# Delta-rule phase: outer head loop unrolled on the scalar and vector engines, convolution tap loading moved into the steps and given its own semaphore

A Trainium2 kernel in raw Bass, reviewed for correctness before it was run.

## The reference

~~~python
import numpy as np
import jax
import jax.numpy as jnp
def _softmax(x, axis=-1):
    return jax.nn.softmax(x, axis=axis)
def _gelu(x):
    return jax.nn.gelu(x, approximate=True)
def _silu(x):
    return jax.nn.silu(x)
def _sigmoid(x):
    return jax.nn.sigmoid(x)
def _layernorm(x, axis=-1, eps=1e-05):
    m = jnp.mean(x, axis=axis, keepdims=True)
    v = jnp.var(x, axis=axis, keepdims=True)
    return (x - m) / jnp.sqrt(v + eps)
def _scatter_add(tgt, idx, src, axis=0):
    return tgt.at[idx].add(src)
def _segment_sum(src, seg, n):
    return jax.ops.segment_sum(src, seg, n)
kernel_name = 'mk_decoder_preln_d1_seqx_r4_6318ef'
def setup_inputs(seed: int=0):
    np.random.seed(seed)
    _w = jnp.asarray
    def _rec_inputs():
        import jax
        import jax.numpy as jnp
        _rk = jax.random.key(seed)
        x = 7.22e-05 + 1 * jax.random.normal(jax.random.fold_in(_rk, 1), (8, 256, 512), jnp.float32)
        _lenS = 256 - jax.random.randint(jax.random.fold_in(_rk, 7), (8,), 0, max(1, 256 // 4) + 1, jnp.int32)
        _lenS2 = 256 - jax.random.randint(jax.random.fold_in(_rk, 8), (8,), 0, max(1, 256 // 4) + 1, jnp.int32)
        _ctx_512P = jax.random.normal(jax.random.fold_in(_rk, 11), (8, 16, 128), jnp.float32)
        _ctx_512c = jax.random.dirichlet(jax.random.fold_in(_rk, 511), 0.3 * jnp.ones((16,), jnp.float32), (8, 256))
        _ctx_512t = jnp.einsum('bsk,bkd->bsd', _ctx_512c, _ctx_512P)
        _ctx_512t = _ctx_512t * jax.lax.rsqrt(jnp.mean(jnp.square(_ctx_512t)) + 1e-12) * 0.953939
        ctx_512 = -0.000514642 + 1.00011 * (_ctx_512t + 0.3 * jax.random.normal(jax.random.fold_in(_rk, 611), (8, 256, 128), jnp.float32))
        return (x, ctx_512)
    x, ctx_512 = _rec_inputs()
    def _L0_attn_setup():
        import jax, jax.numpy as jnp
        import numpy as np
        from jax import lax
        B, T, D = (2, 256, 512)
        HK, HV = (8, 16)
        DK, DV = (128, 128)
        KW = 4
        EPS = 1e-06
        KEY_DIM = HK * DK
        VALUE_DIM = HV * DV
        CONV_DIM = 2 * KEY_DIM + VALUE_DIM
        def _causal_conv_silu(x, w):
            k = w.shape[1]
            xp = jnp.pad(x, ((0, 0), (0, 0), (k - 1, 0)))
            y = sum((w[:, j][None, :, None] * xp[:, :, j:j + x.shape[2]] for j in range(k)))
            return jax.nn.silu(y)
        def _l2norm(x):
            return x * lax.rsqrt(jnp.sum(x * x, -1, keepdims=True) + 1e-06)
        key = jax.random.key(seed)
        ks = jax.random.split(key, 9)
        w = lambda k, shape, s=0.02: jax.random.normal(k, shape, jnp.float32) * s
        return {'hidden_states': jax.random.normal(ks[0], (B, T, D), jnp.float32), 'W_qkv': w(ks[1], (D, CONV_DIM)), 'W_z': w(ks[2], (D, VALUE_DIM)), 'W_b': w(ks[3], (D, HV)), 'W_a': w(ks[4], (D, HV)), 'conv_w': w(ks[5], (CONV_DIM, KW), 0.5), 'dt_bias': jnp.ones((HV,), jnp.float32), 'A_log': jnp.log(jax.random.uniform(ks[6], (HV,), jnp.float32, 0.001, 16.0)), 'norm_weight': jnp.ones((DV,), jnp.float32), 'W_out': w(ks[7], (VALUE_DIM, D))}
    _L0_attn_all = _L0_attn_setup()
    _L0_attn_in = {k: v for k, v in _L0_attn_all.items() if k in ('W_qkv', 'W_z', 'W_b', 'W_a', 'conv_w', 'dt_bias', 'A_log', 'norm_weight', 'W_out')}
    del _L0_attn_all
    def _L0_xattn_setup():
        import jax, jax.numpy as jnp
        import numpy as np
        import math
        D_MODEL = 512
        N_HEADS = 16
        N_GROUPS = 4
        HEADS_PER_GROUP = N_HEADS // N_GROUPS
        HEAD_DIM = D_MODEL // N_HEADS
        B, S = (2, 512)
        key = jax.random.key(seed)
        k1, k2, k3, k4, k5 = jax.random.split(key, 5)
        q = jax.random.normal(k1, (B, S, D_MODEL), dtype=jnp.float32)
        k = jax.random.normal(k2, (B, S, N_GROUPS * HEAD_DIM), dtype=jnp.float32)
        v = jax.random.normal(k3, (B, S, N_GROUPS * HEAD_DIM), dtype=jnp.float32)
        lim = 1.0 / math.sqrt(D_MODEL)
        Wc = jax.random.uniform(k4, (D_MODEL, D_MODEL), minval=-lim, maxval=lim, dtype=jnp.float32)
        bc = jax.random.uniform(k5, (D_MODEL,), minval=-lim, maxval=lim, dtype=jnp.float32)
        return {'q': q, 'k': k, 'v': v, 'Wc': Wc, 'bc': bc}
    _L0_xattn_all = _L0_xattn_setup()
    _L0_xattn_in = {k: v for k, v in _L0_xattn_all.items() if k in ('Wc', 'bc')}
    del _L0_xattn_all
    def _L0_ffn_setup():
        import jax, jax.numpy as jnp
        import numpy as np
        BLOCK = 32
        SCALE_EMAX = 127.0
        def _quantize_elem(x, ebits, mfrac, max_norm):
            ax = jnp.abs(x)
            priv = jnp.floor(jnp.log2(jnp.where(ax == 0, 1.0, ax)))
            min_exp = float(-2 ** (ebits - 1) + 2)
            priv = jnp.maximum(priv, min_exp)
            scale = jnp.exp2(priv - mfrac)
            q = jnp.round(x / scale) * scale
            return jnp.clip(q, -max_norm, max_norm)
        def _quantize_mx(x, ebits, mfrac, emax_elem, max_norm):
            shp = x.shape
            xb = x.reshape(shp[:-1] + (shp[-1] // BLOCK, BLOCK))
            amax = jnp.max(jnp.abs(xb), axis=-1, keepdims=True)
            sexp = jnp.floor(jnp.log2(jnp.where(amax == 0, 1.0, amax))) - emax_elem
            sexp = jnp.clip(sexp, -SCALE_EMAX, SCALE_EMAX)
            scale = jnp.exp2(sexp)
            q = _quantize_elem(xb / scale, ebits, mfrac, max_norm) * scale
            return q.reshape(shp)
        def _q_act(x):
            return _quantize_mx(x, 2, 3.0, 2.0, 7.5)
        def _q_w(w):
            return _quantize_mx(w, 2, 1.0, 2.0, 6.0)
        def _mx_linear(x, w):
            return jnp.einsum('bsh,oh->bso', _q_act(x), _q_w(w))
        key = jax.random.key(seed)
        k1, k2, k3, k4 = jax.random.split(key, 4)
        B, S, H, I = (1, 1024, 512, 2048)
        x = jax.random.normal(k1, (B, S, H), dtype=jnp.float32)
        w_gate = jax.random.normal(k2, (I, H), dtype=jnp.float32) * 0.02
        w_up = jax.random.normal(k3, (I, H), dtype=jnp.float32) * 0.02
        w_down = jax.random.normal(k4, (H, I), dtype=jnp.float32) * 0.02
        return {'x': x, 'w_gate': w_gate, 'w_up': w_up, 'w_down': w_down}
    _L0_ffn_all = _L0_ffn_setup()
    _L0_ffn_in = {k: v for k, v in _L0_ffn_all.items() if k in ('w_gate', 'w_up', 'w_down')}
    del _L0_ffn_all
    return {'x': x, 'ctx_512': ctx_512, 'L0_attn_W_qkv': _L0_attn_in['W_qkv'], 'L0_attn_W_z': _L0_attn_in['W_z'], 'L0_attn_W_b': _L0_attn_in['W_b'], 'L0_attn_W_a': _L0_attn_in['W_a'], 'L0_attn_conv_w': _L0_attn_in['conv_w'], 'L0_attn_dt_bias': _L0_attn_in['dt_bias'], 'L0_attn_A_log': _L0_attn_in['A_log'], 'L0_attn_norm_weight': _L0_attn_in['norm_weight'], 'L0_attn_W_out': _L0_attn_in['W_out'], 'L0_xattn_Wc': _L0_xattn_in['Wc'], 'L0_xattn_bc': _L0_xattn_in['bc'], 'L0_ffn_w_gate': _L0_ffn_in['w_gate'], 'L0_ffn_w_up': _L0_ffn_in['w_up'], 'L0_ffn_w_down': _L0_ffn_in['w_down']}
def reference(x, ctx_512, L0_attn_W_qkv, L0_attn_W_z, L0_attn_W_b, L0_attn_W_a, L0_attn_conv_w, L0_attn_dt_bias, L0_attn_A_log, L0_attn_norm_weight, L0_attn_W_out, L0_xattn_Wc, L0_xattn_bc, L0_ffn_w_gate, L0_ffn_w_up, L0_ffn_w_down):
    import jax
    import jax.numpy as jnp
    def _L0_attn_ref(hidden_states, W_qkv, W_z, W_b, W_a, conv_w, dt_bias, A_log, norm_weight, W_out):
        import jax, jax.numpy as jnp
        import numpy as np
        from jax import lax
        B, T, D = (2, 256, 512)
        HK, HV = (8, 16)
        DK, DV = (128, 128)
        KW = 4
        EPS = 1e-06
        KEY_DIM = HK * DK
        VALUE_DIM = HV * DV
        CONV_DIM = 2 * KEY_DIM + VALUE_DIM
        def _causal_conv_silu(x, w):
            k = w.shape[1]
            xp = jnp.pad(x, ((0, 0), (0, 0), (k - 1, 0)))
            y = sum((w[:, j][None, :, None] * xp[:, :, j:j + x.shape[2]] for j in range(k)))
            return jax.nn.silu(y)
        def _l2norm(x):
            return x * lax.rsqrt(jnp.sum(x * x, -1, keepdims=True) + 1e-06)
        Bb, Tt, _ = hidden_states.shape
        mixed = hidden_states @ W_qkv
        mixed = _causal_conv_silu(mixed.transpose(0, 2, 1), conv_w).transpose(0, 2, 1)
        q, k, v = jnp.split(mixed, [KEY_DIM, 2 * KEY_DIM], axis=-1)
        q = q.reshape(Bb, Tt, HK, DK)
        k = k.reshape(Bb, Tt, HK, DK)
        v = v.reshape(Bb, Tt, HV, DV)
        z = (hidden_states @ W_z).reshape(Bb, Tt, HV, DV)
        beta = jax.nn.sigmoid(hidden_states @ W_b)
        g = -jnp.exp(A_log) * jax.nn.softplus(hidden_states @ W_a + dt_bias)
        rep = HV // HK
        q = jnp.repeat(q, rep, axis=2)
        k = jnp.repeat(k, rep, axis=2)
        q = _l2norm(q) * DK ** (-0.5)
        k = _l2norm(k)
        qs = q.transpose(1, 0, 2, 3)
        ks = k.transpose(1, 0, 2, 3)
        vs = v.transpose(1, 0, 2, 3)
        gs = g.transpose(1, 0, 2)
        bs = beta.transpose(1, 0, 2)
        def step(S, inp):
            qt, kt, vt, gt, bt = inp
            S = S * jnp.exp(gt)[..., None, None]
            v_adj = (vt - jnp.einsum('bhk,bhkv->bhv', kt, S)) * bt[..., None]
            S = S + kt[..., None] * v_adj[..., None, :]
            o = jnp.einsum('bhk,bhkv->bhv', qt, S)
            return (S, o)
        S0 = jnp.zeros((Bb, HV, DK, DV), jnp.float32)
        _, o = lax.scan(step, S0, (qs, ks, vs, gs, bs))
        o = o.transpose(1, 0, 2, 3)
        var = jnp.mean(o * o, -1, keepdims=True)
        o = o * lax.rsqrt(var + EPS) * norm_weight
        o = o * jax.nn.silu(z)
        return o.reshape(Bb, Tt, VALUE_DIM) @ W_out
    def _L0_xattn_ref(q, k, v, Wc, bc):
        import jax, jax.numpy as jnp
        import numpy as np
        import math
        D_MODEL = 512
        N_HEADS = 16
        N_GROUPS = 4
        HEADS_PER_GROUP = N_HEADS // N_GROUPS
        HEAD_DIM = D_MODEL // N_HEADS
        B, S = (2, 512)
        b, s, _ = q.shape
        qh = q.reshape(b, s, N_GROUPS, HEADS_PER_GROUP, HEAD_DIM).transpose(0, 2, 3, 1, 4)
        kh = k.reshape(b, s, N_GROUPS, HEAD_DIM).transpose(0, 2, 1, 3)
        vh = v.reshape(b, s, N_GROUPS, HEAD_DIM).transpose(0, 2, 1, 3)
        scale = 1.0 / math.sqrt(HEAD_DIM)
        scores = jnp.einsum('bghsd,bgtd->bghst', qh, kh) * scale
        probs = jax.nn.softmax(scores, axis=-1)
        out = jnp.einsum('bghst,bgtd->bghsd', probs, vh)
        out = out.transpose(0, 3, 1, 2, 4).reshape(b, s, D_MODEL)
        return out @ Wc.T + bc
    def _L0_ffn_ref(x, w_gate, w_up, w_down):
        import jax, jax.numpy as jnp
        import numpy as np
        BLOCK = 32
        SCALE_EMAX = 127.0
        def _quantize_elem(x, ebits, mfrac, max_norm):
            ax = jnp.abs(x)
            priv = jnp.floor(jnp.log2(jnp.where(ax == 0, 1.0, ax)))
            min_exp = float(-2 ** (ebits - 1) + 2)
            priv = jnp.maximum(priv, min_exp)
            scale = jnp.exp2(priv - mfrac)
            q = jnp.round(x / scale) * scale
            return jnp.clip(q, -max_norm, max_norm)
        def _quantize_mx(x, ebits, mfrac, emax_elem, max_norm):
            shp = x.shape
            xb = x.reshape(shp[:-1] + (shp[-1] // BLOCK, BLOCK))
            amax = jnp.max(jnp.abs(xb), axis=-1, keepdims=True)
            sexp = jnp.floor(jnp.log2(jnp.where(amax == 0, 1.0, amax))) - emax_elem
            sexp = jnp.clip(sexp, -SCALE_EMAX, SCALE_EMAX)
            scale = jnp.exp2(sexp)
            q = _quantize_elem(xb / scale, ebits, mfrac, max_norm) * scale
            return q.reshape(shp)
        def _q_act(x):
            return _quantize_mx(x, 2, 3.0, 2.0, 7.5)
        def _q_w(w):
            return _quantize_mx(w, 2, 1.0, 2.0, 6.0)
        def _mx_linear(x, w):
            return jnp.einsum('bsh,oh->bso', _q_act(x), _q_w(w))
        gate = _mx_linear(x, w_gate)
        up = _mx_linear(x, w_up)
        inter = jax.nn.silu(gate) * up
        return _mx_linear(inter, w_down)
    x = x + _L0_attn_ref(_layernorm(x, axis=-1), L0_attn_W_qkv, L0_attn_W_z, L0_attn_W_b, L0_attn_W_a, L0_attn_conv_w, L0_attn_dt_bias, L0_attn_A_log, L0_attn_norm_weight, L0_attn_W_out)
    x = x + _L0_xattn_ref(_layernorm(x, axis=-1), ctx_512, ctx_512, L0_xattn_Wc, L0_xattn_bc)
    x = x + _L0_ffn_ref(_layernorm(x, axis=-1), L0_ffn_w_gate, L0_ffn_w_up, L0_ffn_w_down)
    return x
_drawn_inputs = setup_inputs
def setup_inputs(seed=0):
    import zlib
    import numpy as np
    out = dict(_drawn_inputs(seed))
    spreads = {'L0_attn_dt_bias': (1.0, 0.6), 'L0_attn_norm_weight': (1.0, 0.6)}
    factors = {'L0_attn_W_b': 3.786, 'L0_attn_W_a': 8.0, 'L0_attn_A_log': 8.0}
    for name, (base, spread) in spreads.items():
        noise = np.random.default_rng([zlib.crc32(name.encode()), seed]).standard_normal(out[name].shape)
        drawn = base * np.exp(spread * noise) if base else spread * noise
        out[name] = jnp.asarray(drawn.astype(out[name].dtype))
    for name, factor in factors.items():
        out[name] = (out[name] * factor).astype(out[name].dtype)
    return out
~~~

## The kernel before

This version passed the check below.

Parts that the change does not touch are left out, as marked.

~~~python
from contextlib import ExitStack
import concourse.bass as bass
from concourse import mybir
F32 = mybir.dt.float32
F32R = mybir.dt.float32r
F16 = mybir.dt.float16
BF16 = mybir.dt.bfloat16
F8 = mybir.dt.float8e4
I32 = mybir.dt.int32
ALU = mybir.AluOpType
ACT = mybir.ActivationFunctionType
AX_X = mybir.AxisListType.X
P = 128
B, T, D = 8, 256, 512
KT = D // P
TT = B * T // P
HK, HV, DK = 8, 16, 128
PAIRS = B // 2
STEPS = HK * PAIRS
W_COLS = 6 * P
TAPS = 4
LEVELS = 6
H = P // 2
HALVES = (slice(0, H), slice(H, P))
LN_EPS = 1e-5
EPS = 1e-6
MAX_DECAY = 1e4
# ... lines 28 to 39 left out
def prepare(nc, ctx, ident, neg_half, x, W_b, W_a, conv_w, dt_bias, A_log, norm_weight):
    sh = Shared()
    def keep(name, shape, dt):
        return ctx.enter_context(nc.sbuf_tensor(name, shape, dt))
# ... lines 44 to 57 left out
    with ExitStack() as st:
        def sb(name, shape, dt):
            return st.enter_context(nc.sbuf_tensor(name, shape, dt))
        def ps(name, shape, dt):
            return st.enter_context(nc.psum_tensor(name, shape, dt))
        def sem(name):
            return st.enter_context(nc.semaphore(name))
# ... lines 65 to 102 left out
        R = TT // 2
        BEFORE = 2
        with nc.Block() as block:
            @block.sync
            def _(sp):
                def load(i, k):
                    sp.dma_start(x_sb[:, bass.ds(2 * i + k, 1), :], x.rearrange("b (k p) d -> p (b k) d", p=P)[
                        :, bass.ds(2 * i + k, 1), :]).then_inc(x_in[k], 16)
                for k in range(2):
                    load(0, k)
# ... lines 113 to 267 left out
            def _(pe):
# ... lines 269 to 286 left out
                pe.wait_ge(small_in, 32)
                with pe.Fori(1, R // 2) as j:
                    for odd in range(2):
                        transposes(2 * j + odd - 1)
# ... lines 291 to 304 left out
            def _(act):
# ... lines 306 to 311 left out
                def copy_gates(i, odd):
                    act.wait_ge(ba_ps, i + 1 + BEFORE)
                    act.activation(ba_t[:, bass.ds(2 * i, 2), :], ps_bat[odd][:, :, :], ACT.Copy).then_inc(ba_done, 1)
                act.sem_inc(ba_done, BEFORE)
                copy_turned(0, 0)
                with act.Fori(1, R // 2) as j:
                    for odd in range(2):
                        copy_turned(2 * j + odd - 1, 1 - odd)
# ... lines 320 to 337 left out
def delta_rule(nc, sh, W_qkv, W_z, out_t):
    with ExitStack() as st:
        def sb(name, shape, dt):
            return st.enter_context(nc.sbuf_tensor(name, shape, dt))
        def sem(name):
            return st.enter_context(nc.semaphore(name))
        N2 = 2 * T
        S = range(2)
        TILES = W_COLS // P
        RAW = 3
        CONVS = 4 * (TAPS - 1)
        FIRST = 1
        LATE = 4
        w_raw = [sb(f"w_raw{i}", [P, KT, P], F32) for i in range(RAW)]
        w_hi = sb("w_hi", [P, KT, W_COLS], F32R)
        w_lo = sb("w_lo", [P, KT, W_COLS], F32R)
        taps = sb("taps", [P, 4, TAPS], F32)
        conv_in = sb("conv_in", [P, 4, 2, T + TAPS - 1], F32)
        qkv = sb("qkv", [P, 4, N2], F32)
# ... lines 357 to 385 left out
        v_r = [sb(f"v_r{s}", [P, 2, P], F32R) for s in S]
        resid = v_r
        v = [sb(f"v{s}", [P, 4, P], F32) for s in S]
        w = [sb(f"w{s}", [P, 4, P], F32) for s in S]
        o = [sb(f"o{s}", [P, 4, P], F32) for s in S]
        w_decayed, o_off = kk_diag, qk_diag
        o_out = [sb(f"o_out{s}", [P, 2, T], F32) for s in S]
        o_ss = [sb(f"o_ss{s}", [P, 4], F32) for s in S]
        o_var = [sb(f"o_var{s}", [P, 4], F32) for s in S]
        o_scale = [sb(f"o_scale{s}", [P, 4], F32) for s in S]
        proj = [st.enter_context(nc.psum_tensor(f"proj{i}", [P, N2], F32)) for i in range(2)]
        bank_a = [st.enter_context(nc.psum_tensor(f"bank_a{s}", [P, 4, P], F32)) for s in S]
        bank_b = [st.enter_context(nc.psum_tensor(f"bank_b{s}", [P, 4, P], F32)) for s in S]
        bank_c = [st.enter_context(nc.psum_tensor(f"bank_c{s}", [P, 4, P], F32)) for s in S]
        w_in = [sem(f"w_in{i}") for i in range(RAW)]
        w_hi_done, w_lo_done = sem("w_hi_done"), sem("w_lo_done")
        proj_ps = sem("proj_ps")
        proj_ev = sem("proj_ev")
        conv = sem("conv")
        th_done, silu_done = sem("th_done"), sem("silu_done")
        sq_done, ss_ps, ss_done, len_done = sem("sq_done"), sem("ss_ps"), sem("ss_done"), sem("len_done")
        inv_done, eps_done = sem("inv_done"), sem("eps_done")
        z_th_done, z_done = sem("z_th_done"), sem("z_done")
        gate_done, cols_done = sem("gate_done"), sem("cols_done")
        def two(name):
            return [sem(f"{name}{s}") for s in S]
        def folded(bank):
            return bank[:, 0:2, :].rearrange("p a (h c) -> p (a h) c", h=2)
        kk_ps, qk_ps, d_ps, mask_done = two("kk_ps"), two("qk_ps"), two("d_ps"), two("mask_done")
        kk_done, qk_done, kk_off_done, qk_off_done = two("kk_done"), two("qk_done"), two("kk_off_done"), two("qk_off_done")
        decay_done, a_done, half_done, ia_done = two("decay_done"), two("a_done"), two("half_done"), two("ia_done")
        low_done, quarter_go = two("low_done"), sem("quarter_go")
        v_ps, v_done, x0_done, t0_ps = two("v_ps"), two("v_done"), two("x0_done"), two("t0_ps")
        r_ps, r_done, x_ps, x_done, t_ps, t_done = (two("r_ps"), two("r_done"), two("x_ps"), two("x_done"), two("t_ps"),
                                                    two("t_done"))
        w_ps, w0_done, aw_ps, res_done, w_done = two("w_ps"), two("w0_done"), two("aw_ps"), two("res_done"), two("w_done")
        wd_done, yz_ps, v2_done, vr_done, off_done = (two("wd_done"), two("yz_ps"), two("v2_done"), two("vr_done"),
# ... lines 423 to 425 left out
        with nc.Block() as zero:
            @zero.sync
            def _(sp):
                for j in range(RAW):
                    sp.dma_start(w_raw[j][:, :, :], W_qkv.rearrange("(k p) c -> p k c", p=P)[
                        :, :, HK * DK * j:HK * DK * j + P]).then_inc(w_in[j], 16)
                for s in S:
                    sp.sem_inc(out_dma[s], 16 * FIRST)
            @zero.tensor
            def _(pe):
                pe.sem_inc(ss_ps, FIRST)
            @zero.scalar
            def _(act):
                for s in S:
                    act.sem_inc(o0_done[s], FIRST)
                act.sem_inc(z_th_done, FIRST)
            @zero.gpsimd
            def _(pool):
# ... lines 444 to 450 left out
                for done in (z_done, len_done, *ia_done):
                    pool.sem_inc(done, FIRST)
            @zero.vector
            def _(dve):
# ... lines 455 to 461 left out
                dve.memset(g_cols[:, :, :], 0.0)
                for done in (conv, *o1_done, *res_done):
                    dve.sem_inc(done, FIRST)
        with nc.Block() as block:
            @block.sync
            def _(sp):
                def load_tile(g, ahead, to, j):
                    src, width, at = ((W_qkv, P, 0), (W_qkv, P, HK * DK), (W_qkv, 2 * P, 2 * HK * DK),
                                      (W_qkv, 2 * P, 2 * HK * DK + P), (W_z, 2 * P, 0), (W_z, 2 * P, P))[j]
                    columns = src.rearrange("(k p) c -> p k c", p=P)[:, :, bass.ds(width * g + width * ahead + at, P)]
                    if j >= RAW or not (isinstance(to, int) and to == 0):
                        sp.wait_ge(w_lo_done, TILES * to + j - RAW + 1)
                    sp.dma_start(w_raw[j % RAW][:, :, :], columns).then_inc(w_in[j % RAW], 16)
                def store(n):
                    for s in S:
                        sp.wait_ge(out_done[s], n + 1)
                        sp.dma_start(out_t[bass.ds(n, 1), s, :, :].rearrange("a p c -> p (a c)"),
                                     o_out[s][:, :, :].rearrange("p e t -> p (e t)")).then_inc(out_dma[s], 16)
                def key_head(g, ahead):
                    for j in range(RAW):
                        load_tile(g, ahead, g + 1, j)
                    with sp.Fori(0, PAIRS) as p:
                        store(PAIRS * g + p)
                    for j in range(RAW, TILES):
                        load_tile(g, ahead, g + 1, j)
                for j in range(RAW, TILES):
                    load_tile(0, 0, 0, j)
                with sp.Fori(0, HK - 1) as g:
                    key_head(g, 1)
                key_head(HK - 1, 0)
                for n in (STEPS, STEPS + 1):
                    store(n)
                for s in S:
                    sp.wait_ge(out_dma[s], 16 * (STEPS + 2 + FIRST))
            @block.tensor
            def _(pe):
                def project(n, g, p, first, last):
                    tok = bass.ds(N2 * p, N2)
                    for part in range(first, last):
                        j, k = part // KT, part % KT
# ... lines 502 to 516 left out
                def decay_sums(n, squares_read):
                    if squares_read is not None:
                        pe.wait_ge(ss_done, squares_read)
                    for s in S:
                        if s == 1 and squares_read is not None:
                            pe.wait_ge(proj_ev, TILES * n)
                        pe.wait_ge(mask_done[s], n + 1)
# ... lines 524 to 526 left out
                def scores(n):
                    k = qkv[:, 1, :]
                    blocks = [(slice(T * s, T * s + P), slice(T * s + P, T * s + T), slice(T * s, T * s + T)) for s in S]
                    for s in S:
                        b0, b1, both = blocks[s]
                        pe.wait_ge(o0_done[s], n + FIRST)
                        pe.matmul(bank_a[s][:, 0:2, :], k[:, b0], k[:, both], start=True, stop=True)
                        pe.matmul(bank_a[s][:, 2, :], k[:, b1], k[:, b1], start=True, stop=True).then_inc(kk_ps[s], 1)
                    for s in S:
                        b0, b1, both = blocks[s]
                        pe.wait_ge(res_done[s], 2 * n + FIRST)
                        pe.matmul(bank_b[s][:, 0:2, :], k[:, b0], qkv[:, 0, both], start=True, stop=True)
                        pe.matmul(bank_b[s][:, 2, :], k[:, b1], qkv[:, 0, b1], start=True,
# ... lines 540 to 549 left out
                def first_inverse(n, s):
                    pe.wait_ge(x0_done[s], n + 1)
                    pe.wait_ge(o1_done[s], n + FIRST)
                    pe.sem_inc(quarter_go, 1)
                    for hb in range(4):
# ... lines 555 to 607 left out
                def residual(n, k, s):
                    pe.wait_ge(w0_done[s], 2 * n + k + 1)
                    if k == 0:
                        pe.wait_ge(ia_done[s], n + 1 + FIRST)
                    else:
                        pe.wait_ge(off_done[s], n + 1)
# ... lines 614 to 617 left out
                def correct(n, k, s):
                    pe.wait_ge(res_done[s], 2 * n + k + 1 + FIRST)
                    for e in range(2):
                        last = pe.matmul(bank_c[s][:, e, :], inv_r[s][:, 2 * k + e, :], resid[s][:, e, :],
# ... lines 622 to 652 left out
                def step(n, g, p):
                    projects = p is not None
                    def parts(first, last):
                        if projects:
# ... lines 657 to 702 left out
                decay_sums(0, None)
                with pe.Fori(0, HK) as g:
                    with pe.Fori(0, PAIRS) as p:
                        step(PAIRS * g + p, g, p)
                step(STEPS, None, None)
                to_channels(STEPS + 1, False)
            @block.scalar
            def _(act):
                def tile_copy(n, j):
                    act.wait_ge(proj_ps, TILES * n + j + 1)
                    src = proj[j % 2][:, :]
                    if j < 4:
                        by_batch = src.rearrange("p (b t) -> p b t", b=2)
                        act.wait_ge(conv, CONVS * n + FIRST)
                        act.activation(conv_in[:, j, :, TAPS - 1:], by_batch, ACT.Copy)
                        act.wait_ge(*((qk_ps[1], n + 1) if j < 2 else (v_ps[1], n + 1)))
                        act.activation(qkv[:, j, :].rearrange("p (b t) -> p b t", b=2), by_batch, ACT.Copy,
                                       scale=taps[:, j, TAPS - 1:]).then_inc(proj_ev, 1)
                    else:
                        act.wait_ge(z_done, n + 1 + FIRST)
                        act.activation(z_raw[:, j - 4, :], src, ACT.Copy).then_inc(proj_ev, 1)
                def split(g, j):
                    act.wait_ge(w_in[j % RAW], 16 * (TILES // RAW * g + j // RAW + 1))
                    act.activation(w_hi[:, :, P * j:P * j + P], w_raw[j % RAW][:, :, :], ACT.Copy).then_inc(w_hi_done, 1)
                def mask_gates(n, copied):
                    for s in S:
                        if copied is not None:
                            act.wait_ge(cols_done, copied)
                            act.wait_ge(d_ps[s], copied)
                        for i in range(2):
                            for hb in range(4):
                                last = act.activation(g_mask[s][:, i, hb, :], sh.mask_ge[:, :], ACT.Copy,
                                                      scale=g_cols[:, s, 4 * i + hb:4 * i + hb + 1])
                        last.then_inc(mask_done[s], 1)
                def squares(n):
                    for s in S:
                        act.wait_ge(o0_done[s], n + FIRST)
                        act.wait_ge(o1_done[s], n + FIRST)
                        for hb in range(4):
                            last = act.activation(squared[s][:, hb, :], o[s][:, hb, :], ACT.Square,
                                                  accum_out=o_ss[s][:, hb:hb + 1])
                        last.then_inc(oss_done[s], 1)
                def step(n, project, this_g, next_g):
                    for s in S:
                        act.wait_ge(d_ps[s], n + 1)
                        act.activation(decay[s][:, :, :], proj[s][:, :].rearrange("p (h t) -> p h t", h=4),
                                       ACT.Exp).then_inc(decay_done[s], 1)
                    act.wait_ge(conv, CONVS * n + FIRST)
                    act.wait_ge(ss_ps, n + FIRST)
                    act.activation(th[:, :, :], qkv[:, 2:4, :], ACT.Tanh).then_inc(th_done, 1)
                    squares(n)
                    for s in S:
                        act.wait_ge(kk_done[s], n + 1)
                        act.activation(kk_off[s][:, :], bank_a[s][:, 1, :], ACT.Copy).then_inc(kk_off_done[s], 1)
                    def inverse_turned(s):
                        act.wait_ge(t0_ps[s], n + 1)
                        act.activation(inv[s][:, :, :].rearrange("p h c -> p (h c)"),
                                       bank_c[s][:, 0, :].bitcast(F16), ACT.Copy).then_inc(t_done[s], 1)
                    def value_copies(s):
                        act.wait_ge(len_done, n + FIRST)
                        act.wait_ge(v_ps[s], n + 1)
                        act.activation(v_r[s][:, :, :], bank_a[s][:, 0:2, :], ACT.Copy, scale=k_len[:, 2 * s:2 * s + 1])
                        for k in range(2):
                            last = act.activation(v[s][:, 2 * k:2 * k + 2, :], bank_a[s][:, 2 * k:2 * k + 2, :], ACT.Copy,
                                                  scale=k_len[:, 2 * s + k:2 * s + k + 1])
                        last.then_inc(v_done[s], 1)
                    inverse_turned(0)
# ... lines 770 to 777 left out
                    for l in range(LEVELS):
# ... lines 779 to 793 left out
                        if project:
                            if l in (0, 3):
                                tile_copy(n, 1 + l // 2)
                            if l == 3:
                                act.wait_ge(conv, CONVS * n + CONVS // 2 + FIRST)
                                act.wait_ge(silu_done, 3 * n + 1)
                                act.activation(th[:, :, :], qkv[:, 0:2, :], ACT.Tanh).then_inc(th_done, 1)
                            if l == 5:
                                tile_copy(n, 3)
                            if this_g is not None and l in (0, 1):
                                split(this_g, 4 + l)
                            if next_g is not None and l in (1, 2, 5):
                                split(next_g, l - 1 if l < 5 else 2)
                        if l == 1:
                            for s in S:
# ... lines 809 to 816 left out
                    if project:
# ... lines 818 to 820 left out
                        mask_gates(n + 1, n + 1)
                        if next_g is not None:
                            split(next_g, 3)
                    for s in S:
                        act.wait_ge(v2_done[s], n + 1)
                        act.activation(v_r[s][:, :, :], v[s][:, 2:4, :], ACT.Copy).then_inc(vr_done[s], 1)
                    for s in S:
                        for e in range(2):
                            last = act.activation(o_off[s][:, e, :], bank_b[s][:, 2 + e, :], ACT.Copy,
                                                  scale=gate_off[:, s, e:e + 1])
                        last.then_inc(off_done[s], 1)
                    w_copy(1)
                    if project:
                        tile_copy(n, 5)
                        act.wait_ge(proj_ev, TILES * n + TILES)
                        act.activation(z_th[:, :, :], z_raw[:, :, :], ACT.Tanh, scale=0.5).then_inc(z_th_done, 1)
                    for s in S:
                        act.wait_ge(o_ps[s], 2 * n + 1)
                        act.activation(o[s][:, 0:2, :], bank_a[s][:, 0:2, :], ACT.Copy).then_inc(o0_done[s], 1)
                for j in range(LATE):
                    split(0, j)
                mask_gates(0, None)
                with act.Fori(0, HK) as g:
                    step(PAIRS * g, True, g, None)
                    with act.Fori(1, PAIRS - 1) as p:
                        step(PAIRS * g + p, True, None, None)
                    step(PAIRS * g + PAIRS - 1, True, None, g + 1)
                step(STEPS, False, None, None)
                squares(STEPS + 1)
            @block.vector
            def _(dve):
                def tap(n, j, k):
                    at = 2 * k + j if j < 2 else CONVS // 4 * j + k
                    out = qkv[:, j, :].rearrange("p (b t) -> p b t", b=2)
                    if k == 0:
                        dve.wait_ge(proj_ev, TILES * n + j + 1)
                    else:
                        dve.wait_ge(conv, CONVS * n + (at - 1 if j < 2 else at) + FIRST)
                    dve.scalar_tensor_tensor(out=out, in0=conv_in[:, j, :, k:k + T], scalar=taps[:, j, k:k + 1], in1=out,
                                             op0=ALU.mult, op1=ALU.add).then_inc(conv, 1)
                def silu(n, i):
                    tiles, places = (slice(2, 4), slice(0, 2)) if i == 0 else (slice(i - 1, i), slice(i - 1, i))
                    dve.wait_ge(th_done, 2 * n + (1 if i == 0 else 2))
                    dve.scalar_tensor_tensor(out=qkv[:, tiles, :], in0=th[:, places, :], scalar=1.0, in1=qkv[:, tiles, :],
                                             op0=ALU.add, op1=ALU.mult).then_inc(silu_done, 1)
# ... lines 866 to 877 left out
                def gated(n):
                    for s in S:
                        dve.wait_ge(ot_ps[s], n + 1)
                        dve.wait_ge(z_done, n + FIRST)
                        dve.wait_ge(out_dma[s], 16 * (n + FIRST))
                        dve.scalar_tensor_tensor(out=o_out[s][:, :, :], in0=proj[s][:, :].rearrange("p (e t) -> p e t", e=2),
                                                 scalar=sh.norm_half[:, 0:1], in1=z_silu[:, :, T * s:T * s + T],
                                                 op0=ALU.mult, op1=ALU.mult).then_inc(out_done[s], 1)
                def z_gate(n):
                    dve.wait_ge(z_th_done, n + FIRST)
                    for s in S:
                        dve.wait_ge(out_done[s], n + 1)
                    dve.scalar_tensor_tensor(out=z_silu[:, :, :], in0=z_th[:, :, :], scalar=1.0, in1=z_raw[:, :, :],
                                             op0=ALU.add, op1=ALU.mult).then_inc(z_done, 1)
                def key_gate(n):
                    dve.wait_ge(ss_done, n)
                    dve.reciprocal(k_inv[:, :], sumsq[:, 4:8]).then_inc(inv_done, 1)
                    dve.wait_ge(inv_done, n)
                    dve.tensor_tensor(gate[:, :, :].rearrange("p s (k e) -> p s k e", k=2),
                                      sh.gates[:, bass.ds(2 * n, 2), 0:4].rearrange("p s (k e) -> p s k e", k=2),
                                      bcast(k_inv[:, :].rearrange("p (s k) -> p s k", k=2), 3, 2),
                                      ALU.mult).then_inc(gate_done, 1)
                def off_gate(n):
                    for s in S:
                        dve.wait_ge(off_done[s], n)
                        dve.wait_ge(ovar[s], n)
                    dve.tensor_copy(gate_off[:, :, 0:2], sh.gates[:, bass.ds(2 * n, 2), 4:6])
                    dve.tensor_tensor(gate_off[:, :, 2:4], sh.gates[:, bass.ds(2 * n, 2), 6:8],
                                      bcast(k_inv[:, :].rearrange("p (s k) -> p s k", k=2)[:, :, 0], 2, 2),
                                      ALU.mult).then_inc(gate_done, 1)
                    dve.tensor_copy(q_eps_last[:, :], q_eps[:, :]).then_inc(eps_done, 1)
                    dve.wait_ge(eps_done, 2 * n - 1)
                    dve.tensor_scalar(q_eps[:, :], sumsq[:, 0:4], float(DK) * EPS, None, ALU.mult).then_inc(eps_done, 1)
                def step(n, project, this_g, next_g):
                    if project:
                        dve.wait_ge(mask_done[1], n + 1)
                        dve.tensor_copy(g_cols[:, :, :], sh.gates[:, bass.ds(2 * n + 2, 2), 8:16]).then_inc(cols_done, 1)
                    for s in S:
                        dve.wait_ge(kk_ps[s], n + 1)
                        dve.tensor_tensor(kk_diag[s][:, :, :], bank_a[s][:, 0:3:2, :], bcast(sh.mask_gt[:, :], 1, 2),
                                          ALU.mult).then_inc(kk_done[s], 1)
                        dve.wait_ge(decay_done[s], n + 1)
                        dve.wait_ge(kk_done[s], n + 1)
                        dve.wait_ge(ia_done[s], n + FIRST)
                        for hb in range(4):
                            last = dve.scalar_tensor_tensor(out=a_t[s][:, hb, :], in0=decay[s][:, hb, :],
                                                            scalar=gate[:, s, hb:hb + 1], in1=kk_diag[s][:, hb // 2, :],
                                                            op0=ALU.mult, op1=ALU.mult)
                        last.then_inc(a_done[s], 1)
                        dve.wait_ge(a_done[s], n + 1)
                        for rows in HALVES:
                            last = dve.tensor_tensor(a_half[s][rows, :, :], a_t[s][rows, :, rows],
# ... lines 930 to 947 left out
                    for l in range(LEVELS):
# ... lines 949 to 973 left out
                        if l == 4:
                            z_gate(n)
                        if this_g is not None and l in (0, 1):
                            split(4 + l, TILES * this_g + 5 + l)
                        if next_g is not None and l in (2, 3):
                            split(l - 2, TILES * next_g + l - 1)
                    def take_residual(k):
                        for s in S:
# ... lines 982 to 994 left out
                    v_tap(2, 1)
                    if next_g is not None:
                        split(2, TILES * next_g + 3)
                    for s in S:
                        add_correction(0, s)
# ... lines 1000 to 1004 left out
                    if project:
                        dve.wait_ge(ss_ps, n + 1 + FIRST)
                        dve.tensor_scalar(sumsq[:, :], proj[0][:, 0:8], EPS, None, ALU.add).then_inc(ss_done, 1)
                    v_tap(2, 2)
                    for s in S:
                        dve.wait_ge(yz_ps[s], n + 1)
                        for e in range(2):
                            last = dve.scalar_tensor_tensor(out=v[s][:, 2 + e, :], in0=bank_b[s][:, e, :],
                                                            scalar=gate_off[:, s, e:e + 1], in1=v[s][:, 2 + e, :],
                                                            op0=ALU.mult, op1=ALU.add)
                        last.then_inc(v2_done[s], 1)
                    v_tap(3, 0)
                    if next_g is not None:
                        split(3, TILES * next_g + 4)
                    if project:
                        key_gate(n + 1)
                    take_residual(1)
                    v_tap(3, 1)
                    for s in S:
                        add_correction(1, s)
                    v_tap(3, 2)
                    if project:
                        off_gate(n + 1)
                    for s in S:
                        dve.wait_ge(o_ps[s], 2 * n + 2)
                        dve.wait_ge(off_done[s], n + 1)
                        dve.tensor_tensor(o[s][:, 2:4, :], bank_c[s][:, 0:2, :], o_off[s][:, :, :],
                                          ALU.subtract).then_inc(o1_done[s], 1)
                for j in range(LATE):
                    split(j, j + 1)
                with dve.Fori(0, HK) as g:
                    dve.wait_ge(conv, CONVS * PAIRS * g + FIRST)
                    by_kind = sh.conv_half[:, 0:2 * HK, :].rearrange("p (a h) j -> p a h j", a=2)
                    dve.tensor_copy(taps[:, 0:2, :], by_kind[:, :, bass.ds(g, 1), :].rearrange("p a h j -> p a (h j)"))
                    dve.tensor_copy(taps[:, 2:4, :], sh.conv_half[:, bass.ds(2 * HK + 2 * g, 2), :])
                    dve.drain()
                    step(PAIRS * g, True, g, None)
                    with dve.Fori(1, PAIRS - 1) as p:
                        step(PAIRS * g + p, True, None, None)
                    step(PAIRS * g + PAIRS - 1, True, None, g + 1)
                step(STEPS, False, None, None)
                for s in S:
                    dve.wait_ge(ovar[s], STEPS + 1)
                dve.wait_ge(eps_done, 2 * STEPS)
                dve.tensor_copy(q_eps_last[:, :], q_eps[:, :]).then_inc(eps_done, 1)
                dve.wait_ge(eps_done, 2 * STEPS + 1)
                variances(STEPS + 1)
                gated(STEPS + 1)
            @block.gpsimd
            def _(pool):
                def normalise(n):
                    for s in S:
                        pool.wait_ge(ovar[s], n + 1)
                        pool.tensor_tensor(o_scale[s][:, :], o_var[s][:, :], sh.neg_half[:, 0:4], ALU.pow).then_inc(opow[s], 1)
                    for s in S:
                        pool.wait_ge(opow[s], n + 1)
                        pool.tensor_tensor(o[s][:, :, :], o[s][:, :, :], bcast(o_scale[s][:, :], 2, P),
                                           ALU.mult).then_inc(on_done[s], 1)
                def step(n, project):
# ... lines 1064 to 1068 left out
                    if project:
# ... lines 1070 to 1072 left out
                        pool.tensor_tensor(k_len[:, :], sumsq[:, 4:8], pos_half[:, :], ALU.pow).then_inc(len_done, 1)
                with pool.Fori(0, HK) as g:
                    with pool.Fori(0, PAIRS) as p:
                        step(PAIRS * g + p, True)
                step(STEPS, False)
                normalise(STEPS + 1)
        clear_semaphores(nc, w_in[0], out_dma[1])
def attend(nc, ident, neg_half, x, ctx_in, out_t, W_out, Wc, bc, w_gate, w_up, w_down, x2_dram, xq_dram, wq_dram):
    HEADS, GROUPS, HD = 16, 4, 32
    PER = HEADS // GROUPS
    SCALE = float(HD) ** -0.5
    KO = HV
    KE = KO // 2
    U = range(2)
    E = range(2)
    QB = 32
    NB = D // QB
    EXP = 0x7F800000
    RAW = 3
    CHUNKS = 6
    with ExitStack() as st:
        def sb(name, shape, dt):
            return st.enter_context(nc.sbuf_tensor(name, shape, dt))
        def sem(name):
            return st.enter_context(nc.semaphore(name))
# ... lines 1098 to 1146 left out
        WP = KO // 2
        wc_raw = [probs_t[u][:, :, :, :].rearrange("p o j t -> p o (j t)") for u in U]
        wc_t = x2
        ps_s = [[st.enter_context(nc.psum_tensor(f"ps_s{u}{i}", [P, 2 * T], F32)) for i in range(2)] for u in U]
        ps_v = [st.enter_context(nc.psum_tensor(f"ps_v{u}", [P, KT, P], F32)) for u in U]
        ps_y = st.enter_context(nc.psum_tensor("ps_y", [P, D], F32))
        ps_t = st.enter_context(nc.psum_tensor("ps_c", [P, D], F32))
# ... lines 1154 to 1180 left out
        with nc.Block() as block:
            @block.sync
            def _(sp):
                def load_outputs(b, u, e):
                    sp.wait_ge(o_lo_done[e], 2 * b + u)
                    sp.dma_start(o_raw[e][:, :, :],
                                 o_by_batch[bass.ds(b, 1), e, :, :, u * P:u * P + P].rearrange("a d g t -> (a d) g t")
                                 ).then_inc(o_in[e], 16)
                def load_x(b, u):
                    sp.wait_ge(x1_done[u], b)
                    sp.dma_start(x_in[u][:, :], x[bass.ds(b, 1), u * P:u * P + P, :].rearrange("a t d -> (a t) d")
                                 ).then_inc(x_dma[u], 16)
                def load_context(b):
                    sp.wait_ge(rep_done, b)
                    sp.dma_start(ctx_k[:, :, :], ctx_in[bass.ds(b, 1), :, :].rearrange("a (k t) c -> t (a k) c", t=P)
                                 ).then_inc(ctx_k_in, 16)
                def load_values(b):
                    for u in U:
                        sp.wait_ge(pv_ps[u], GROUPS * b)
                    sp.dma_start(ctx_v[:, :, :], ctx_in[bass.ds(b, 1), :, :].rearrange("a (k t) c -> t (a k) c", t=P)
                                 ).then_inc(ctx_v_in, 16)
                def load_chunk(b, i):
# ... lines 1203 to 1301 left out
            def _(pe):
                PIECES = 4 * KE // 2
# ... lines 1304 to 1377 left out
                AHEAD = KE // 2
# ... lines 1379 to 1824 left out
def feed_forward(nc, ident_f32, x2_dram, xq_dram, wq_dram, out):
    I = 4 * D
    QB = 32
    KI = I // P
    CH = I // D
    HALF = KI // 2
    NB = I // 2 // QB
    EXP = 0x7F800000
    CHUNKS = 6
    U = range(2)
    with ExitStack() as st:
        def sb(name, shape, dt):
            return st.enter_context(nc.sbuf_tensor(name, shape, dt))
        def sem(name):
            return st.enter_context(nc.semaphore(name))
# ... lines 1840 to 1857 left out
        ps_g = [st.enter_context(nc.psum_tensor(f"ps_g{i}", [P, D], F32)) for i in range(2)]
        ps_u = [st.enter_context(nc.psum_tensor(f"ps_u{i}", [P, D], F32)) for i in range(2)]
        ps_d = st.enter_context(nc.psum_tensor("ps_d", [P, D], F32))
        ps_q = [st.enter_context(nc.psum_tensor(f"ps_q{h}", [P, HALF, P], BF16)) for h in range(2)]
        ps_x = st.enter_context(nc.psum_tensor("ps_x", [P, KT, P], BF16))
# ... lines 1863 to 2106 left out
def decoder(nc, x, ctx_512, W_qkv, W_z, W_b, W_a, conv_w, dt_bias, A_log, norm_weight, W_out, Wc, bc, w_gate, w_up, w_down,
            out):
    out_t = nc.dram_tensor("out_t", [STEPS + 2, 2, P, 2 * T], F32, kind="Internal").ap()
    x2_dram = nc.dram_tensor("x2_dram", [TT, P, D], F32, kind="Internal").ap()
    xq_dram = nc.dram_tensor("xq_dram", [TT, P, D], BF16, kind="Internal").ap()
    wq_dram = nc.dram_tensor("wq_dram", [6 * B, P, D], BF16, kind="Internal").ap()
    with ExitStack() as always:
        ident = always.enter_context(nc.sbuf_tensor("ident", [P, P], F32))
        neg_half = always.enter_context(nc.sbuf_tensor("neg_half", [P, 8], F32))
# ... lines 2116 to 2121 left out
_INS = ["x", "ctx_512", "L0_attn_W_qkv", "L0_attn_W_z", "L0_attn_W_b", "L0_attn_W_a", "L0_attn_conv_w", "L0_attn_dt_bias",
        "L0_attn_A_log", "L0_attn_norm_weight", "L0_attn_W_out", "L0_xattn_Wc", "L0_xattn_bc", "L0_ffn_w_gate",
        "L0_ffn_w_up", "L0_ffn_w_down"]
_OUTS = [((B, T, D), "float32")]
def kernel(**inputs):
# ... lines 2127 to 2132 left out
    for name in _INS:
        a = _np.ascontiguousarray(inputs[name])
        arrays[f"in_{name}_dram"] = a
        args.append(nc.dram_tensor(f"in_{name}_dram", a.shape, _mybir.dt.from_np(a.dtype), kind="ExternalInput").ap())
    for i, (shape, dtype) in enumerate(_OUTS):
        dt = _mybir.dt.from_np(_np.dtype(dtype))
        args.append(nc.dram_tensor(f"out_{i}_dram", shape, dt, kind="ExternalOutput").ap())
# ... lines 2140 to 2143 left out
~~~

## The change

The loops over the eight key heads on the scalar and vector queues become Python loops, so head indices are constants and no hardware back edge is paid per head. The convolution taps of the next head are copied at the end of the current head's last step instead of in front of a drain at the head of the loop. A new semaphore, `taps_done`, orders that copy before the scalar engine's tile copies. With the index known at build time, the last head no longer splits weight tiles for a head that does not exist.

~~~diff
--- before.py
+++ after.py
@@ -400,9 +400,9 @@
         w_in = [sem(f"w_in{i}") for i in range(RAW)]
         w_hi_done, w_lo_done = sem("w_hi_done"), sem("w_lo_done")
         proj_ps = sem("proj_ps")
         proj_ev = sem("proj_ev")
-        conv = sem("conv")
+        conv, taps_done = sem("conv"), sem("taps_done")
         th_done, silu_done = sem("th_done"), sem("silu_done")
         sq_done, ss_ps, ss_done, len_done = sem("sq_done"), sem("ss_ps"), sem("ss_done"), sem("len_done")
         inv_done, eps_done = sem("inv_done"), sem("eps_done")
         z_th_done, z_done = sem("z_th_done"), sem("z_done")
@@ -747,8 +747,10 @@
                         act.wait_ge(d_ps[s], n + 1)
                         act.activation(decay[s][:, :, :], proj[s][:, :].rearrange("p (h t) -> p h t", h=4),
                                        ACT.Exp).then_inc(decay_done[s], 1)
                     act.wait_ge(conv, CONVS * n + FIRST)
+                    if this_g is not None:
+                        act.wait_ge(taps_done, this_g + 1)
                     act.wait_ge(ss_ps, n + FIRST)
                     act.activation(th[:, :, :], qkv[:, 2:4, :], ACT.Tanh).then_inc(th_done, 1)
                     squares(n)
                     for s in S:
@@ -839,13 +841,13 @@
                         act.activation(o[s][:, 0:2, :], bank_a[s][:, 0:2, :], ACT.Copy).then_inc(o0_done[s], 1)
                 for j in range(LATE):
                     split(0, j)
                 mask_gates(0, None)
-                with act.Fori(0, HK) as g:
+                for g in range(HK):
                     step(PAIRS * g, True, g, None)
                     with act.Fori(1, PAIRS - 1) as p:
                         step(PAIRS * g + p, True, None, None)
-                    step(PAIRS * g + PAIRS - 1, True, None, g + 1)
+                    step(PAIRS * g + PAIRS - 1, True, None, g + 1 if g + 1 < HK else None)
                 step(STEPS, False, None, None)
                 squares(STEPS + 1)
             @block.vector
             def _(dve):
@@ -907,8 +909,13 @@
                                       ALU.mult).then_inc(gate_done, 1)
                     dve.tensor_copy(q_eps_last[:, :], q_eps[:, :]).then_inc(eps_done, 1)
                     dve.wait_ge(eps_done, 2 * n - 1)
                     dve.tensor_scalar(q_eps[:, :], sumsq[:, 0:4], float(DK) * EPS, None, ALU.mult).then_inc(eps_done, 1)
+                def head_taps(g):
+                    dve.wait_ge(conv, CONVS * PAIRS * g + FIRST)
+                    by_kind = sh.conv_half[:, 0:2 * HK, :].rearrange("p (a h) j -> p a h j", a=2)
+                    dve.tensor_copy(taps[:, 0:2, :], by_kind[:, :, g, :])
+                    dve.tensor_copy(taps[:, 2:4, :], sh.conv_half[:, 2 * HK + 2 * g:2 * HK + 2 * g + 2, :]).then_inc(taps_done, 1)
                 def step(n, project, this_g, next_g):
                     if project:
                         dve.wait_ge(mask_done[1], n + 1)
                         dve.tensor_copy(g_cols[:, :, :], sh.gates[:, bass.ds(2 * n + 2, 2), 8:16]).then_inc(cols_done, 1)
@@ -1024,25 +1031,23 @@
                         add_correction(1, s)
                     v_tap(3, 2)
                     if project:
                         off_gate(n + 1)
+                    if next_g is not None:
+                        head_taps(next_g)
                     for s in S:
                         dve.wait_ge(o_ps[s], 2 * n + 2)
                         dve.wait_ge(off_done[s], n + 1)
                         dve.tensor_tensor(o[s][:, 2:4, :], bank_c[s][:, 0:2, :], o_off[s][:, :, :],
                                           ALU.subtract).then_inc(o1_done[s], 1)
                 for j in range(LATE):
                     split(j, j + 1)
-                with dve.Fori(0, HK) as g:
-                    dve.wait_ge(conv, CONVS * PAIRS * g + FIRST)
-                    by_kind = sh.conv_half[:, 0:2 * HK, :].rearrange("p (a h) j -> p a h j", a=2)
-                    dve.tensor_copy(taps[:, 0:2, :], by_kind[:, :, bass.ds(g, 1), :].rearrange("p a h j -> p a (h j)"))
-                    dve.tensor_copy(taps[:, 2:4, :], sh.conv_half[:, bass.ds(2 * HK + 2 * g, 2), :])
-                    dve.drain()
+                head_taps(0)
+                for g in range(HK):
                     step(PAIRS * g, True, g, None)
                     with dve.Fori(1, PAIRS - 1) as p:
                         step(PAIRS * g + p, True, None, None)
-                    step(PAIRS * g + PAIRS - 1, True, None, g + 1)
+                    step(PAIRS * g + PAIRS - 1, True, None, g + 1 if g + 1 < HK else None)
                 step(STEPS, False, None, None)
                 for s in S:
                     dve.wait_ge(ovar[s], STEPS + 1)
                 dve.wait_ge(eps_done, 2 * STEPS)
~~~

## The check

The check is the build for the chip, then a run in the instruction-level simulator with its race detector on. The run must end, and the outputs must be finite and agree with the reference within bounds. The ways it can end:

A. it passes
B. a data race: two accesses to the same memory (SBUF, PSUM or DRAM) that nothing orders, a PSUM bank conflict among them
C. a semaphore race: a wait that different increments can meet, or an increment or clear that is not ordered with a wait and can change what the wait sees
D. deadlock or hang: instructions wait on each other for ever, whether the build finds the cycle, the simulator stops, or the run times out
E. NaN or inf turns up in an output or on the way
F. wrong values: finite, but they differ from the reference by more than the check allows
G. a read of memory that was never written or still holds another tile's data, or an access out of bounds
H. the build refuses the kernel: no space, an operand or instruction that the hardware rules do not allow, or a check of the builder such as low-precision accumulation
I. the chip stops the program with an error

## The review, before the run

**Order of `taps`.** The vector engine writes `taps` in `head_taps`. The scalar engine reads it in `tile_copy` as `scale=taps[:, j, TAPS - 1:]`, and the vector engine reads it in `tap`.

- Write after read: `head_taps(g)` waits for `conv >= CONVS * PAIRS * g + FIRST`. For g=1 that is 12·4+1 = 49, reached after `v_tap(3, 2)` of step 3. Each tap chain starts behind `proj_ev`, so the scalar reads are covered too.
- Read after write: the scalar engine waits for `taps_done >= this_g + 1`. `head_taps(0)` gives 1 and `head_taps(next_g)` gives next_g+1, so the counts agree.
- Vector reads of its own write: `tap` at k=0 waits for `proj_ev`, which the scalar engine raises after waiting on `taps_done`. The removed `drain` is therefore replaced.
- No cycle: `head_taps(next_g)` precedes the vector engine's `o_ps` wait and needs nothing from the scalar engine's next step.

**Shapes.** `by_kind[:, :, g, :]` is [P, 2, 4], matching `taps[:, 0:2, :]`. The v slice is rows 16+2g to 17+2g of 32. Both are in range.

**Semaphore supply.** One more semaphore on top of roughly a hundred stays under the 256 on the core, of which some are reserved. It is allocated between `w_in[0]` and `out_dma[1]`, the two ends handed to `clear_semaphores`.

**Loop variables.** `PAIRS * g + p` is now an integer plus a loop variable. `bass.ds` with plain integers is already used, for example in `load_tile(0, 0, 0, j)`.

**Weight tile ring: `w_raw`, `w_in`, `w_hi_done`, `w_lo_done`.** The change makes `next_g` None for the last head on both engines, which removes four splits. This ring has a third party, the sync queue, and the diff does not touch it.

Vector splits, each taken to raise `w_lo_done` by 1 (the `split` body is not shown, but the counts passed to it fit):

- Prologue, `for j in range(LATE)`: 4.
- `this_g` splits 4 and 5, eight heads: 16.
- `next_g` splits 0 to 3, formerly eight heads, now seven: 28 instead of 32.
- Total now 48; before, 52.

The sync queue still ends with `key_head(HK - 1, 0)`, so `to` is 8. `load_tile` waits for `TILES * to + j - RAW + 1`:

- j = 0, 1, 2: waits for 46, 47, 48. All are met after head 7's splits 4 and 5. These loads refill `w_raw` and nobody reads them, which is harmless in itself.
- Then the four stores of steps 28 to 31.
- j = 3, 4, 5: waits for 49, 50, 51.

The previous version reached 52, so these trailing loads passed: the unneeded splits of head 8 released them. Now the semaphore stops at 48. The shown `zero` increments do not include `w_lo_done`, and the j=3 formula for head 0 (a wait for 1) leaves no room for a hidden offset.

**What follows.** The sync queue stops before `for n in (STEPS, STEPS + 1): store(n)`. `out_dma[s]` then holds 16·(32+1) = 528. `gated(32)` needs 528 and passes. `gated(33)` needs 16·34 = 544, which only store 32 would bring, so the vector queue stops as well. The block never ends and the later phases never start.

**Other letters.** The three surplus loads are ordered by `w_lo_done` against the last reads of `w_raw`, so no data race appears first. Their unawaited `w_in` increments against the later clear could matter only if the block ended. No numeric formula changed.

The place that deserves the least trust is `key_head(HK - 1, 0)` with the last three `load_tile` calls.

A 3%, B 1%, C 2%, D 91%, E 0.5%, F 1%, G 0.5%, H 1%, I 0%.

Forecast: D.

## The result

The version deadlocked.

~~~text
DeadlockException: Deadlock detected!
simulate(): machine quiescent with 6 timeline(s) still parked — deadlock:
  core 0 I-11617: parked on SemWait { wait: SyncWait { sync_type: semaphore, id: 225, ant_name: Some("out_dma0"), wait_mode: sem_ge_imm, wait_value: Some(544), wait_reg: None }, receive_overhead_ns: 7 }
  core 0 I-11620: parked on DeviceAcquire { device: Engine { engine: DVE, component: WAIT_STAGE }, role: OTHER, parts: DeviceParts { mask: 65535, mode: 0 } }
  core 0 I-11686: parked on SemWait { wait: SyncWait { sync_type: semaphore, id: 97, ant_name: Some("barrier_Pool_Activation_PE_DVE_SP_release"), wait_mode: sem_ge_imm, wait_value: Some(1), wait_reg: None }, receive_overhead_ns: 4 }
  core 0 I-11688: parked on SemWait { wait: SyncWait { sync_type: semaphore, id: 97, ant_name: Some("barrier_Pool_Activation_PE_DVE_SP_release"), wait_mode: sem_ge_imm, wait_value: Some(1), wait_reg: None }, receive_overhead_ns: 12 }
  core 0 I-11694: parked on SemWait { wait: SyncWait { sync_type: semaphore, id: 96, ant_name: Some("barrier_Pool_Activation_PE_DVE_SP_gather"), wait_mode: sem_ge_imm, wait_value: Some(4), wait_reg: None }, receive_overhead_ns: 8 }
  core 0 I-925: parked on SemWait { wait: SyncWait { sync_type: semaphore, id: 123, ant_name: Some("w_lo_done"), wait_mode: sem_ge_imm, wait_value: Some(49), wait_reg: None }, receive_overhead_ns: 0 }
  The program has branches, so an instruction said to be still to come may never run.
  Core 0: SP is stuck at I-925 (DMACopy, kernel.py:474): w_lo_done (Sem123) is 48 and must be >= 49. Everything found on this core that adds to it has run; DVE I-10966 (TensorTensor, kernel.py:871) is the last in program order.
  Core 0: PL is stuck at I-11694 (EventSemaphore, just after kernel.py:1066): barrier_Pool_Activation_PE_DVE_SP_gather (Sem96) is 2 and must be >= 4. SP I-11691 (Drain, just after kernel.py:478) would add 1, but comes 9 instructions after I-925, where SP is stuck; 13 more instructions would add to it.
  Core 0: ACT is stuck at I-11686 (EventSemaphore, just after kernel.py:742): barrier_Pool_Activation_PE_DVE_SP_release (Sem97) is 0 and must be >= 1. PL I-11695 (EventSemaphore) would add 4, but comes 1 instruction after I-11694, where PL is stuck; 3 more instructions would add to it.
  Core 0: PE is stuck at I-11688 (EventSemaphore, just after kernel.py:650): barrier_Pool_Activation_PE_DVE_SP_release (Sem97) is 0 and must be >= 1. PL I-11695 (EventSemaphore) would add 4, but comes 1 instruction after I-11694, where PL is stuck; 3 more instructions would add to it.
[cut]
~~~

## The repair

A later version passed the same check. Against the failing version:

~~~diff
--- before.py
+++ after.py
@@ -482,19 +482,20 @@
                         load_tile(g, ahead, g + 1, j)
                     with sp.Fori(0, PAIRS) as p:
                         store(PAIRS * g + p)
                     for j in range(RAW, TILES):
                         load_tile(g, ahead, g + 1, j)
                 for j in range(RAW, TILES):
                     load_tile(0, 0, 0, j)
                 with sp.Fori(0, HK - 1) as g:
                     key_head(g, 1)
-                key_head(HK - 1, 0)
+                with sp.Fori(0, PAIRS) as p:
+                    store(PAIRS * (HK - 1) + p)
                 for n in (STEPS, STEPS + 1):
                     store(n)
                 for s in S:
                     sp.wait_ge(out_dma[s], 16 * (STEPS + 2 + FIRST))
             @block.tensor
             def _(pe):
                 def project(n, g, p, first, last):
                     tok = bass.ds(N2 * p, N2)
                     for part in range(first, last):
~~~

## Why

**The lines at fault.** On both the scalar and the vector queue the last step of a head became `step(PAIRS * g + PAIRS - 1, True, None, g + 1 if g + 1 < HK else None)`. For g = 7 this passes None, so the splits of weight tiles 0 to 3 for the non-existent head 8 disappear on both engines. The sync queue still ran `key_head(HK - 1, 0)`, whose six loads take that head's places in the ring (`to` is 8), though with `ahead` 0 they fetch head 7's columns again. Surplus loads and surplus splits had been a matched pair; the change removed only one half.

**The count.** The vector engine's splits raise `w_lo_done`:
- Prologue: 4.
- Tiles 4 and 5 of eight heads: 16.
- Tiles 0 to 3 of the next head, now for seven heads: 28.

The sum is 48, where the previous version had 52. The body of `split` is among the lines left out, but the tool's "w_lo_done (Sem123) is 48" agrees with one increment per split.

With `to` = 8, `sp.wait_ge(w_lo_done, TILES * to + j - RAW + 1)` asks for 46 to 51 as j runs from 0 to 5. The first three waits are met. The value 49 belongs to j = 3 and to no other load in the block, since `to` = 7 asks for at most 45.

**The order of the stop.**
1. In code order the sync queue issues loads j = 0 to 2 of its last `key_head`, then the four stores of steps 28 to 31. It then reaches load j = 3 and waits for 49.
2. Nothing later on any queue would raise `w_lo_done`. The tool says that everything it found that adds to it has run. This wait is starved rather than part of a cycle.
3. Behind it on the sync queue stand `store(32)` and `store(33)`. With 32 stores done, `out_dma[s]` is 16·(32 + 1) = 528.
4. The vector engine's final `gated(STEPS + 1)` needs 16·(33 + 1) = 544, the value printed for `out_dma0`. Only `store(32)` would bring it.
5. Scalar and tensor engines wait at the end-of-block barrier for Pool's release. Pool waits there with 2 of the 4 arrivals it needs.

**The repair.** `key_head(HK - 1, 0)` is replaced by a loop that only stores steps 28 to 31. The highest `w_lo_done` wait left on the sync queue is 45, from the call for g = 6, against a final value of 48.

The loads still needed remain. For example, scalar `split(7, 5)` needs `w_in[2]` at 16·16. Slot 2 receives 1 load in the `zero` block, 1 in the prologue and 14 from seven heads. The final `out_dma` wait of 16·35 is met by the initial 16 plus 34 stores.

This cures the fault: producer and consumer again agree on the number of heads, and useless transfers are gone.

**What has no part in it.** `taps_done`, `head_taps` and the removed `drain` are untouched by the repair, and that version passed. Unrolling the loop only made the condition on g possible.

Restoring a plain `g + 1` on both engines should bring the count back to 52, but in this version it would also call `head_taps(8)`, which indexes past the eight heads of `by_kind`, so that call would need its own guard; this alternative was not run.

## On a chip

The chip would very likely hang too, because no instruction is left that could raise `w_lo_done` to 49. This rests on the code's counts and on the Trainium skill's "Debugging Trainium Hangs", which gives unsatisfiable semaphore waits as a usual cause of kernel hangs; the failing version was not run on a chip.

## The review in hindsight

The review forecast D and had the cause. The step that decided it was treating the weight ring as having a third party, the sync queue, "and the diff does not touch it", and then counting `w_lo_done` to its end: 48 against waits of 46 to 51. It placed the stop at j = 3 with the wait for 49, and followed it to the vector engine's wait for 544. The tool printed all three numbers.

It counted through the missing `split` body by checking the arguments at the call sites, and said so. It also closed the more conspicuous suspicion, the removed `dve.drain()`, with `proj_ev` and `taps_done`, and the later passing version kept that part as it was. The semaphore total of roughly a hundred was an estimate, but nothing hung on it.

## What to carry to other kernels

When a change drops the surplus last trip of a pipeline on some queues, list every queue that takes part in the ring and count the last trip on each. A prefetch past the end may be useless as data and still be the partner of a wait. Compare the final value of each semaphore with the largest wait on it, including in code the change does not touch. A queue starved in this way also holds back whatever follows it in order, here the last stores, so other engines can appear stuck on unrelated semaphores.
